# A change to a kernel

A Trainium2 kernel in raw Bass. Each change is traced through the code before it is run; then its result is given, and at the end why.

## The reference

~~~python
import numpy as np
import jax
import jax.numpy as jnp
def _softmax(x, axis=-1):
    return jax.nn.softmax(x, axis=axis)
def _gelu(x):
    return jax.nn.gelu(x, approximate=True)
def _silu(x):
    return jax.nn.silu(x)
def _sigmoid(x):
    return jax.nn.sigmoid(x)
def _layernorm(x, axis=-1, eps=1e-05):
    m = jnp.mean(x, axis=axis, keepdims=True)
    v = jnp.var(x, axis=axis, keepdims=True)
    return (x - m) / jnp.sqrt(v + eps)
def _scatter_add(tgt, idx, src, axis=0):
    return tgt.at[idx].add(src)
def _segment_sum(src, seg, n):
    return jax.ops.segment_sum(src, seg, n)
kernel_name = 'mk_xattn_ffn_d1_seqx_r2_62bb82'
def setup_inputs(seed: int=0):
    np.random.seed(seed)
    _w = jnp.asarray
    def _rec_inputs():
        import jax
        import jax.numpy as jnp
        _rk = jax.random.key(seed)
        x = 7.22e-05 + 1 * jax.random.normal(jax.random.fold_in(_rk, 1), (2, 2048, 512), jnp.float32)
        _lenS = 2048 - jax.random.randint(jax.random.fold_in(_rk, 7), (2,), 0, max(1, 2048 // 4) + 1, jnp.int32)
        _lenS2 = 128 - jax.random.randint(jax.random.fold_in(_rk, 8), (2,), 0, max(1, 128 // 4) + 1, jnp.int32)
        _ctx_1024P = jax.random.normal(jax.random.fold_in(_rk, 11), (2, 16, 512), jnp.float32)
        _ctx_1024c = jax.random.dirichlet(jax.random.fold_in(_rk, 511), 0.3 * jnp.ones((16,), jnp.float32), (2, 128))
        _ctx_1024t = jnp.einsum('bsk,bkd->bsd', _ctx_1024c, _ctx_1024P)
        _ctx_1024t = _ctx_1024t * jax.lax.rsqrt(jnp.mean(jnp.square(_ctx_1024t)) + 1e-12) * 0.953939
        ctx_1024 = 4.13588e-05 + 0.999923 * (_ctx_1024t + 0.3 * jax.random.normal(jax.random.fold_in(_rk, 611), (2, 128, 512), jnp.float32))
        return (x, ctx_1024)
    x, ctx_1024 = _rec_inputs()
    def _L0_xattn_setup():
        import jax, jax.numpy as jnp
        import numpy as np
        EMBED_DIM = 512
        B, QL, KL = (4, 1024, 1024)
        key = jax.random.key(seed)
        k1, k2, k3, k4 = jax.random.split(key, 4)
        hidden_states = jax.random.normal(k1, (B, QL, EMBED_DIM), dtype=jnp.float32)
        decoder_hidden_states = jax.random.normal(k2, (B, KL, EMBED_DIM), dtype=jnp.float32)
        Wq = jax.random.normal(k3, (EMBED_DIM, EMBED_DIM), dtype=jnp.float32) * (1.0 / np.sqrt(EMBED_DIM))
        Wkv = jax.random.normal(k4, (EMBED_DIM, 2 * EMBED_DIM), dtype=jnp.float32) * (1.0 / np.sqrt(EMBED_DIM))
        return {'hidden_states': hidden_states, 'decoder_hidden_states': decoder_hidden_states, 'Wq': Wq, 'Wkv': Wkv}
    _L0_xattn_all = _L0_xattn_setup()
    _L0_xattn_in = {k: v for k, v in _L0_xattn_all.items() if k in ('Wq', 'Wkv')}
    del _L0_xattn_all
    def _L0_ffn_setup():
        import jax, jax.numpy as jnp
        import numpy as np
        BLOCK = 32
        W_BITS = 4
        ACT_BITS = 16
        def act_qdq(x):
            qmax = 2.0 ** (ACT_BITS - 1) - 1.0
            scale = jnp.maximum(jnp.max(jnp.abs(x)) / qmax, 1e-12)
            return jnp.clip(jnp.round(x / scale), -qmax - 1.0, qmax) * scale
        def fixed_qdq_u16(x):
            scale = 1.0 / 65536.0
            return jnp.clip(jnp.round(x / scale), 0.0, 65535.0) * scale
        def lpbq_dequant(w):
            O, I = w.shape
            qmax = 2.0 ** (W_BITS - 1) - 1.0
            wb = w.reshape(O, I // BLOCK, BLOCK)
            s = jnp.maximum(jnp.max(jnp.abs(wb), axis=-1, keepdims=True) / qmax, 1e-12)
            wq = jnp.clip(jnp.round(wb / s), -qmax - 1.0, qmax) * s
            return wq.reshape(O, I)
        key = jax.random.key(seed)
        k1, k2, k3, k4 = jax.random.split(key, 4)
        B, S, H, I = (2, 2048, 512, 1536)
        x = jax.random.normal(k1, (B, S, H), jnp.float32)
        w_gate = jax.random.normal(k2, (I, H), jnp.float32) * 0.02
        w_up = jax.random.normal(k3, (I, H), jnp.float32) * 0.02
        w_down = jax.random.normal(k4, (H, I), jnp.float32) * 0.02
        return {'x': x, 'w_gate': w_gate, 'w_up': w_up, 'w_down': w_down}
    _L0_ffn_all = _L0_ffn_setup()
    _L0_ffn_in = {k: v for k, v in _L0_ffn_all.items() if k in ('w_gate', 'w_up', 'w_down')}
    del _L0_ffn_all
    return {'x': x, 'ctx_1024': ctx_1024, 'L0_xattn_Wq': _L0_xattn_in['Wq'], 'L0_xattn_Wkv': _L0_xattn_in['Wkv'], 'L0_ffn_w_gate': _L0_ffn_in['w_gate'], 'L0_ffn_w_up': _L0_ffn_in['w_up'], 'L0_ffn_w_down': _L0_ffn_in['w_down']}
def reference(x, ctx_1024, L0_xattn_Wq, L0_xattn_Wkv, L0_ffn_w_gate, L0_ffn_w_up, L0_ffn_w_down):
    import jax
    import jax.numpy as jnp
    def _L0_xattn_ref(hidden_states, decoder_hidden_states, Wq, Wkv):
        import jax, jax.numpy as jnp
        import numpy as np
        EMBED_DIM = 512
        B, QL, KL = (4, 1024, 1024)
        d = Wq.shape[0]
        scale = 1.0 / np.sqrt(d)
        query = hidden_states @ Wq
        kv = decoder_hidden_states @ Wkv
        key, value = jnp.split(kv, 2, axis=-1)
        scores = jnp.einsum('bqd,bkd->bqk', query, key) * scale
        w = jax.nn.softmax(scores, axis=-1)
        return jnp.einsum('bqk,bkd->bqd', w, value)
    def _L0_ffn_ref(x, w_gate, w_up, w_down):
        import jax, jax.numpy as jnp
        import numpy as np
        BLOCK = 32
        W_BITS = 4
        ACT_BITS = 16
        def act_qdq(x):
            qmax = 2.0 ** (ACT_BITS - 1) - 1.0
            scale = jnp.maximum(jnp.max(jnp.abs(x)) / qmax, 1e-12)
            return jnp.clip(jnp.round(x / scale), -qmax - 1.0, qmax) * scale
        def fixed_qdq_u16(x):
            scale = 1.0 / 65536.0
            return jnp.clip(jnp.round(x / scale), 0.0, 65535.0) * scale
        def lpbq_dequant(w):
            O, I = w.shape
            qmax = 2.0 ** (W_BITS - 1) - 1.0
            wb = w.reshape(O, I // BLOCK, BLOCK)
            s = jnp.maximum(jnp.max(jnp.abs(wb), axis=-1, keepdims=True) / qmax, 1e-12)
            wq = jnp.clip(jnp.round(wb / s), -qmax - 1.0, qmax) * s
            return wq.reshape(O, I)
        x = act_qdq(x)
        up = act_qdq(x @ lpbq_dequant(w_up).T)
        gate = act_qdq(x @ lpbq_dequant(w_gate).T)
        sig = fixed_qdq_u16(jax.nn.sigmoid(gate))
        gate = act_qdq(gate * sig)
        o = act_qdq(gate * up)
        return o @ lpbq_dequant(w_down).T
    x = x + _L0_xattn_ref(_layernorm(x, axis=-1), ctx_1024, L0_xattn_Wq, L0_xattn_Wkv)
    x = x + _L0_ffn_ref(_layernorm(x, axis=-1), L0_ffn_w_gate, L0_ffn_w_up, L0_ffn_w_down)
    return x
_drawn_inputs = setup_inputs
def setup_inputs(seed=0):
    import zlib
    import numpy as np
    out = dict(_drawn_inputs(seed))
    spreads = {}
    factors = {}
    for name, (base, spread) in spreads.items():
        noise = np.random.default_rng([zlib.crc32(name.encode()), seed]).standard_normal(out[name].shape)
        drawn = base * np.exp(spread * noise) if base else spread * noise
        out[name] = jnp.asarray(drawn.astype(out[name].dtype))
    for name, factor in factors.items():
        out[name] = (out[name] * factor).astype(out[name].dtype)
    return out
~~~

## The kernel

This version passes the check below. Parts that the changes do not touch are left out, as marked.

~~~python
from contextlib import ExitStack
import concourse.bass as bass
from concourse import mybir
P = 128
B, S, D = 2, 2048, 512
KV = 128
I = 1536
T = B * S
EPS = 1e-5
QMAX = 32767.0
TINY = 1e-12
BLK = 32
NG = T // 512
TI = 4
KC = D // P
OC = I // P
UPG = OC // 2
NU = NG * UPG
GPB = NG // B
UW = 1024
NBLK = OC * D // BLK
SCALE = float(D) ** -0.5
ROUND = 12582912.0
PV_LAG = TI + 3
X2_LAG = PV_LAG + 1
H_LAG = X2_LAG + TI + 3
W_SLOT = NG * TI + 4
WTOP = 2048.0
# ... lines 29 to 33 left out
ALU = mybir.AluOpType
ACT = mybir.ActivationFunctionType
AX = mybir.AxisListType
RMAX = bass.bass_isa.ReduceOp.max
def need(eng, sem, value):
    if isinstance(value, int) and value <= 0:
        return
    eng.wait_ge(sem, value)
def build(nc, x, ctx_in, wq_in, wkv_in, wg_in, wu_in, wd_in, out):
    x_v = x.rearrange("b (p j i) d -> b j p (i d)", p=P, j=GPB, i=TI)
    out_v = out.rearrange("b (p j i) d -> b j p (i d)", p=P, j=GPB, i=TI)
    gate_d = nc.dram_tensor("gate_park", [NU, P, UW], F32).ap()
    up_d = nc.dram_tensor("up_park", [NU, P, UW], F32).ap()
    x2_d = nc.dram_tensor("x2_park", [NG, P, TI * D], F32).ap()
    wd_d = nc.dram_tensor("wdown_park", [P, 12288], F16).ap()
    with ExitStack() as stack:
        def sem(name):
            return stack.enter_context(nc.semaphore(name))
        big = stack.enter_context(nc.sbuf_tensor("big", [P, 51200], F32))
        small = stack.enter_context(nc.sbuf_tensor("small", [P, 1840], F32))
        ps = stack.enter_context(nc.psum_tensor("ps", [P, 8, 512], F32))
        def part(start, words):
            return big[:, start:start + words]
        def cut(start, words):
            return small[:, start:start + words]
        X = part(0, 16384).rearrange("p (g i d) -> p g i d", g=NG, i=TI)
        XT = part(0, 16384).bitcast(F16).rearrange("p (g l k t) -> p g l k t", g=NG, l=2, k=KC)
        OT = part(0, 12288).bitcast(F16).rearrange("p (s l c t) -> p s l c t", s=2, l=2, c=OC)
# ... lines 62 to 65 left out
        HT = part(HT0, 16384).rearrange("p (g k t) -> p g k t", g=NG, k=KC)
# ... lines 67 to 69 left out
        KT = part(HT0 + 6144, 1024).rearrange("p (k s) -> p k s", k=KC)
# ... lines 71 to 75 left out
        WG = part(32768, 6144).bitcast(F16).rearrange("p (l k o) -> p l k o", l=2, k=KC)
        WN = part(38912, 6144)
        U0 = 45056
        WU = part(U0, 6144).bitcast(F16).rearrange("p (l k o) -> p l k o", l=2, k=KC)
        WD = part(U0, 6144).bitcast(F16).rearrange("p (l c n) -> p l c n", l=2, c=OC)
        M = part(U0, 1024).rearrange("p (k b s) -> p k b s", k=KC, b=B)
        V = part(U0 + 1024, 1024).bitcast(F16).rearrange("p (l b d) -> p l b d", l=2, b=B)
# ... lines 83 to 87 left out
        Q = part(HT0, 24576).bitcast(I16).rearrange("p (u w) -> p u w", u=NU)
        up_out = part(40960, 2048).rearrange("p (s w) -> p s w", s=2)
        AHEAD = 4
# ... lines 91 to 93 left out
        def gate_in(j, late):
            return sweep_own[:, j] if j < 2 else (sweep_late if late else sweep_early)[:, j - 2]
        def spare(v, k):
            return part((None, 0, 3072, 4096)[v // 12] + 512 * k, 512)
        def sig_int(v):
            return sigq if v % 2 == 0 or v < 12 else spare(v, 0).bitcast(U16)
        def magnitude(v):
            if v < 12:
                return aq[:, v % 2]
            return aq[:, v % 3] if v % 3 < 2 else spare(v, 1).bitcast(I16)
# ... lines 104 to 107 left out
        x2_in = part(43008, 2048).rearrange("p (s w) -> p s w", s=2)
        bn = cut(0, 192).rearrange("p (n s) -> p n s", n=32)
        ve = cut(256, 32)
        rs1 = cut(288, 32)
        nmax = cut(320, 32)
        rsum = cut(352, 32)
        rinv = cut(384, 32)
        negm = cut(416, 32)
        xsum = cut(192, 32)
        ssq = cut(224, 32)
        rs2 = cut(448, 32)
        ve1 = cut(1504, 32)
        smax = cut(480, 32)
        mv = cut(1800, 16).rearrange("p (n s) -> p n s", n=8)
        wmean = cut(1816, 4)
        half = cut(512, 32)
        bmax = cut(544, 192)
        binv = cut(736, 192)
        bscl = cut(928, 192)
        ident = cut(1120, 128)
        squares = cut(1248, 256).bitcast(mybir.dt.bfloat16)
        aq = cut(0, 1024).bitcast(I16).rearrange("p (s w) -> p s w", s=2)
        sigq = cut(1024, 512).bitcast(U16)
        hcol = cut(1544, 32)
        gcol = cut(1544, 48)
        ucol = cut(1592, 48)
        scol = cut(1640, 2)
        ocol = cut(1688, 21)
        sc = cut(1736, 64)
        names = ("hmx hall gmx gall umx uall smx sall omx oall wmx0 wall0 wmx1 wall1 wmx2 wall2 "
                 "pw0 pw1 pw2 rpw xs xinv fg gt gsc grc ginv fu usc uinv ut urc st ssc sinv src su ot osc "
# ... lines 139 to 161 left out
        g_st = [sem("g_st0"), sem("g_st1")]
        u_mm, u_ev, u_mx = sem("u_mm"), sem("u_ev"), sem("u_mx")
        u_st = [sem("u_st0"), sem("u_st1")]
        g_ld = [sem(f"g_ld{j}") for j in range(6)]
        sinv_d, gs_d, si_d = sem("sinv_d"), sem("gs_d"), sem("si_d")
        ginv_d, q_d, aq_d, sig_d, r_d, a_mx, b_d = (sem(n) for n in
                                                  ("ginv_d", "q_d", "aq_d", "sig_d", "r_d", "a_mx", "b_d"))
        uinv_d, au_d, ag_d, pu_d, po_d, o_mx = (sem(n) for n in ("uinv_d", "au_d", "ag_d", "pu_d", "po_d", "o_mx"))
        r5_ld = [sem(f"r5_ld{s}") for s in range(6)]
        r6_ld = [sem(f"r6_ld{s}") for s in range(4)]
# ... lines 172 to 176 left out
        def batch(g):
            return g // GPB
        @block.sync
        def _(sp):
# ... lines 181 to 197 left out
            def park_gate(g):
                for n in range(UPG):
                    sp.wait_ge(g_ev, g * UPG + n + 1)
                    sp.dma_start(gate_d[g * UPG + n], gate_out[:, n % 2]).then_inc(g_st[n % 2], 16)
# ... lines 202 to 210 left out
            def fetch_gate(v, j, late):
                need(sp, a_mx, v - 5)
                sp.dma_start(gate_in(j, late), gate_d[v]).then_inc(g_ld[j], 16)
# ... lines 214 to 218 left out
            def park_up(n, s):
                sp.wait_ge(u_ev, n + 1)
                sp.dma_start(up_d[n], up_out[:, s]).then_inc(u_st[s], 16)
            def group_a(g, last_late):
                for n in range(UPG):
                    park_up(g * UPG + n, n % 2)
                    for k in (2 * n + AHEAD, 2 * n + AHEAD + 1):
                        fetch_gate(12 * g + k, k % 6, last_late and k >= 12)
# ... lines 227 to 232 left out
            with nc.sync.Fori(1, 2) as g:
                group_a(g, False)
            group_a(2, True)
            for n in range(UPG):
                park_up(3 * UPG + n, n % 2)
                for k in (2 * n + AHEAD, 2 * n + AHEAD + 1):
                    if k < 12:
                        fetch_gate(36 + k, k % 6, True)
            with nc.sync.Fori(4, 6) as g:
                for n in range(UPG):
# ... lines 243 to 251 left out
            with nc.sync.Fori(1, NU // 6) as t:
                for s in range(6):
                    sp.wait_ge(o_mx, 6 * t + s - 5)
                    sp.dma_start(ring5[:, s], up_d[6 * t + s]).then_inc(r5_ld[s], 16)
            sp.wait_ge(wd_st, 16)
# ... lines 257 to 263 left out
            sp.wait_ge(x2_st, 16 * NG)
            sp.wait_ge(o_mx, NU)
            def fetch_x2(g, r):
                sp.dma_start(x2_in[:, r], x2_d[g, :, r * UW:(r + 1) * UW]).then_inc(x2_ld[r], 16)
            def store_out(b, j, g, r):
                sp.wait_ge(fin_d, 2 * g + r + 1)
                sp.dma_start(out_v[b, j, :, r * UW:(r + 1) * UW], x2_in[:, r]).then_inc(out_st[r], 16)
            def fetch_up(n, s):
                sp.wait_ge(uq_d, n - 3)
                sp.dma_start(ring6[:, s], up_d[n]).then_inc(r6_ld[s], 16)
# ... lines 274 to 305 left out
        def _(pool):
            nc.gpsimd.memset(half, -0.5).then_inc(half_d, 1)
            pool.wait_ge(half_d, 1)
            def rstd1(g):
                r = rs1[:, TI * g:TI * g + TI]
                pool.wait_ge(ve1_d, g + 1)
                nc.gpsimd.tensor_tensor(r, ve1[:, TI * g:TI * g + TI], half[:, TI * g:TI * g + TI],
                                        ALU.pow).then_inc(rs1_d, 1)
                pool.wait_ge(rs1_d, 2 * g + 1)
                nc.gpsimd.tensor_scalar(r, r, SCALE, 1.0, ALU.mult, ALU.mult).then_inc(rs1_d, 1)
            for g in range(2):
                rstd1(g)
            def all_max(k, src, dst):
                pool.wait_ge(col_max, k + 1)
                nc.gpsimd.partition_all_reduce(col[dst], col[src], P, RMAX).then_inc(col_all, 1)
            def quant_weights(at, blocks, base):
                w = WN[:, bass.ds(at * blocks * BLK, blocks * BLK)]
                wb = w.rearrange("p (n e) -> p n e", e=BLK)
                inv = binv[:, bass.ds(at * blocks, blocks)].unsqueeze(2).to_broadcast([P, blocks, BLK])
                scl = bscl[:, bass.ds(at * blocks, blocks)].unsqueeze(2).to_broadcast([P, blocks, BLK])
                nc.gpsimd.tensor_tensor(wb, wb, inv, ALU.mult).then_inc(w_inv, 1)
                pool.wait_ge(w_inv, base + at + 1)
                nc.gpsimd.tensor_scalar(w, w, ROUND, 1.0, ALU.add, ALU.mult).then_inc(w_rnd, 1)
                pool.wait_ge(w_rnd, 2 * base + 2 * at + 1)
                nc.gpsimd.tensor_scalar(w, w, -ROUND, 1.0, ALU.add, ALU.mult).then_inc(w_rnd, 1)
                pool.wait_ge(w_rnd, 2 * base + 2 * at + 2)
                nc.gpsimd.tensor_tensor(wb, wb, scl, ALU.mult).then_inc(w_deq, 1)
            def normalise(g):
                c = bass.ds(TI * g, TI)
                pool.wait_ge(ve2_d, g + 1)
                nc.gpsimd.tensor_tensor(rs2[:, c], ve[:, c], half[:, c], ALU.pow).then_inc(rs2_d, 1)
                pool.wait_ge(rs2_d, g + 1)
                for i in range(TI):
                    need(pool, ht_mm, TI * g + i - 3)
                    nc.gpsimd.tensor_scalar(h2[:, i], X[:, g, i], negm[:, bass.ds(TI * g + i, 1)],
                                            rs2[:, bass.ds(TI * g + i, 1)], ALU.add, ALU.mult).then_inc(h2_d, 1)
            all_max(0, "wmx0", "wall0")
            all_max(1, "vmx", "vall")
            pool.wait_ge(w_blk, 1)
            quant_weights(0, NBLK // 8, 0)
            rstd1(2)
            for at in (1, 2):
                quant_weights(at, NBLK // 8, 0)
            rstd1(3)
            for g in range(NG):
                normalise(g)
                if g < 4:
                    rstd1(g + 4)
                if g < 5:
                    quant_weights(g + 3, NBLK // 8, 0)
            all_max(2, "hmx", "hall")
            all_max(3, "wmx1", "wall1")
            pool.wait_ge(w_blk, 2)
            quant_weights(0, NBLK, 8)
            all_max(4, "wmx2", "wall2")
            pool.wait_ge(w_blk, 3)
            quant_weights(0, NBLK, 9)
            all_max(5, "gmx", "gall")
            pool.wait_ge(ginv_d, 1)
            pool.wait_ge(wd_st, 16)
            for s in range(2):
                pool.wait_ge(g_st[s], 16 * NU // 2)
            def gate_int(v):
                pool.wait_ge(g_ld[v % 6], 16 * (v // 6) + 16)
                if v >= 40:
                    pool.wait_ge(a_mx, 36)
                nc.gpsimd.tensor_scalar(Q[:, v], gate_in(v % 6, v >= 36), col["ginv"], 1.0,
                                        ALU.mult, ALU.mult).then_inc(q_d, 1)
            for v in range(NU):
                gate_int(v)
            all_max(6, "smx", "sall")
            pool.wait_ge(sinv_d, 1)
            pool.wait_ge(u_mm, 3 * UPG)
            for v in range(1, NU, 2):
                need(pool, b_d, v - 3)
                nc.gpsimd.tensor_scalar(gate_s[:, v // 2 % 2], Q[:, v], col["sinv"], 1.0,
                                        ALU.mult, ALU.mult).then_inc(gs_d, 1)
                pool.wait_ge(sig_d, NU + v + 1)
                nc.gpsimd.tensor_scalar(gate_in(v % 6, True).bitcast(I32), gate_in(v % 6, True), 65536.0, 1.0,
                                        ALU.mult, ALU.mult).then_inc(si_d, 1)
            all_max(7, "umx", "uall")
            pool.wait_ge(uinv_d, 1)
            for s in range(2):
                pool.wait_ge(u_st[s], 16 * NU // 2)
            for n in range(0, NU, 4):
                pool.wait_ge(r5_ld[n % 6], 16 * (n // 6) + 16)
                need(pool, o_mx, n - 3)
                nc.gpsimd.tensor_scalar(qa5[:, 0], ring5[:, n % 6], col["uinv"], 1.0, ALU.mult, ALU.mult).then_inc(pu_d, 1)
            all_max(8, "omx", "oall")
        @block.tensor
        def _(pe):
            def turn(dst, src):
                return nc.tensor.transpose(dst, src, ident)
            pe.wait_ge(consts, 4)
            pe.wait_ge(ctx_ld, 16)
            for b in range(B):
                for k in range(KC):
                    mm = turn(ps[:, b, k * P:(k + 1) * P], ctx_sb[:, b, k * P:(k + 1) * P])
                mm.then_inc(pro_mm, 1)
            pe.wait_ge(wq_ld, 16)
            for k in range(KC):
                for m in range(KC):
                    mm = turn(ps[:, 4 + k, m * P:(m + 1) * P], wq[:, k, m * P:(m + 1) * P])
                mm.then_inc(pro_mm, 1)
            pe.wait_ge(wk_ld, 16)
            pe.wait_ge(pro_ev, 2)
            for m in range(KC):
                for k in range(KC):
                    mm = nc.tensor.matmul(ps[:, 2 + m // 2, (m % 2) * 256:(m % 2) * 256 + 256],
                                          wkv[:, k, m * P:(m + 1) * P],
                                          ctxT[:, k].rearrange("p b s -> p (b s)"), start=(k == 0), stop=(k == KC - 1))
                if m % 2:
                    mm.then_inc(pro_mm, 1)
            def value(b):
                for k in range(KC):
                    mm = nc.tensor.matmul(ps[:, 4 + b], ctxT[:, k, b], wkv[:, k, D:2 * D],
                                          start=(k == 0), stop=(k == KC - 1))
                mm.then_inc(pro_mm, 1)
            pe.wait_ge(wv_ld, 16)
            pe.wait_ge(pro_ev, 6)
            value(0)
            pe.wait_ge(pro_ev, 8)
            pe.wait_ge(pro_c, 1)
            for h in range(KC):
                for m in range(KC):
                    mm = nc.tensor.matmul(ps[:, 6 + h // 2, (h % 2) * 256:(h % 2) * 256 + 256],
                                          wqT[:, m, h * P:(h + 1) * P], KT[:, m],
                                          start=(m == 0), stop=(m == KC - 1))
                if h % 2:
                    mm.then_inc(pro_mm, 1)
            value(1)
            NT = NG * TI
            def turn_x(n):
                if n % TI == 0:
                    pe.wait_ge(x_ld[n // TI], 16)
                need(pe, xt_ev, n - 1)
                for k in range(KC):
                    mm = turn(ps[:, n % 2, k * P:(k + 1) * P], X[:, n // TI, n % TI, k * P:(k + 1) * P])
                mm.then_inc(xt_mm, 1)
            def scores(n):
                g, i = n // TI, n % TI
                if i == 0:
                    need(pe, exp_d, TI * (g - 1))
                pe.wait_ge(xt_ev, n + 1)
                for k in range(KC):
                    mm = nc.tensor.matmul(ps[:, 2 + g % 2, i * P:(i + 1) * P], xTs[:, n % 2, k], M[:, k, batch(g)],
                                          start=(k == 0), stop=(k == KC - 1))
                mm.then_inc(sc_mm, 1)
            def turn_p(g):
                need(pe, plo_d, g)
                for i in range(TI):
                    pe.wait_ge(exp_d, TI * g + i + 1)
                    mm = turn(ps[:, 4, i * P:(i + 1) * P], Pe[:, i])
                mm.then_inc(pt_mm, 1)
            def attend(n):
                if n == 0:
                    pe.wait_ge(v_d, 2)
                pe.wait_ge(plo_d, n // TI + 1)
                need(pe, x2_d_s, n - 1)
                for a, b in ((0, 0), (0, 1), (1, 0)):
                    mm = nc.tensor.matmul(ps[:, 5 + n % 2], PTs[:, n // TI % 2, a, n % TI], V[:, b, batch(n // TI)],
                                          start=(a + b == 0), stop=(a == 1))
                mm.then_inc(av_mm, 1)
            def turn_h(n):
                need(pe, ht_ev, n)
                pe.wait_ge(h2_d, n + 1)
                for k in range(KC):
                    mm = turn(ps[:, 7, k * P:(k + 1) * P], h2[:, n % 4, k * P:(k + 1) * P])
                mm.then_inc(ht_mm, 1)
            def turn_weights(m, c, bank, gap):
                if c == 0:
                    pe.wait_ge(w_deq, 8 + m)
                if c >= gap:
                    pe.wait_ge(wt_lo, m * OC + c - gap + 1)
                for k in range(KC):
                    at = k * I + c * P if m == 2 else c * D + k * P
                    mm = turn(ps[:, bank, k * P:(k + 1) * P], WN[:, at:at + P])
                mm.then_inc(wt_mm, 1)
            turn_x(0)
            pe.wait_ge(pro_ev, 12)
            for n in range(NT + H_LAG + 1):
                if n + 1 < NT:
                    turn_x(n + 1)
                if n % TI == 2 and TI <= n < NT + TI:
                    turn_p(n // TI - 1)
                if n < NT:
                    scores(n)
                if PV_LAG <= n < NT + PV_LAG:
                    attend(n - PV_LAG)
                if W_SLOT <= n < W_SLOT + OC:
                    if n == W_SLOT:
                        pe.wait_ge(xt_ev, NT)
                        pe.wait_ge(exp_d, NT)
                    turn_weights(0, n - W_SLOT, n % 4, 4)
                if H_LAG <= n < NT + H_LAG:
                    turn_h(n - H_LAG)
            def unit(w, g, n, done):
                for j in range(2):
                    o = (2 * n + j) * P
                    for k in range(KC):
                        if done is g_mm and isinstance(g, int) and g + n + j == 0:
                            pe.wait_ge(hlo_d, k + 1)
                        for a, b in ((0, 0), (1, 0), (0, 1)):
                            mm = nc.tensor.matmul(ps[:, 2 * (n % 2) + j], w[:, a, k, o:o + P], XT[:, g, b, k],
                                                  start=(k == 0 and a + b == 0), stop=(k == KC - 1 and b == 1))
                mm.then_inc(done, 1)
            def product(w, g, mm_sem, ev_sem, turned=None):
                for n in range(UPG):
                    need(pe, ev_sem, g * UPG + n - 1)
                    unit(w, g, n, mm_sem)
                    if turned is not None:
                        for c in (2 * n, 2 * n + 1):
                            turn_weights(turned, c, 4 + c % 4, 4)
            def gate(g, turned=None):
                if not (isinstance(g, int) and g == 0):
                    pe.wait_ge(hlo_d, g + KC)
                product(WG, g, g_mm, g_ev, turned)
            pe.wait_ge(wt_lo, OC)
            gate(0)
            with nc.tensor.Fori(1, 3) as g:
                gate(g)
            gate(3, 1)
            with nc.tensor.Fori(4, 6) as g:
                gate(g)
            gate(6, 2)
            gate(7)
            pe.wait_ge(wt_lo, 2 * OC)
            pe.wait_ge(g_ev, NU)
            product(WU, 0, u_mm, u_ev)
            with nc.tensor.Fori(1, NG) as g:
                product(WU, g, u_mm, u_ev)
            def down(g, s):
                need(pe, fin_d, 2 * g - 2)
                for n in range(UPG):
                    if s == 0 and isinstance(g, int) and 2 * n == OC // 2:
                        pe.wait_ge(wd_ld[1], 16)
                    pe.wait_ge(olo_d, g * UPG + n + 1)
                    for i in range(TI):
                        for c in (2 * n, 2 * n + 1):
                            for a, b in ((0, 0), (0, 1), (1, 0)):
                                mm = nc.tensor.matmul(ps[:, 4 * s + i], OT[:, s, a, c, i * P:(i + 1) * P], WD[:, b, c],
                                                      start=(c == 0 and a + b == 0), stop=(c == OC - 1 and a == 1))
                        if n == UPG - 1 and i % 2:
                            mm.then_inc(dn_mm, 1)
            pe.wait_ge(wd_ld[0], 16)
            pe.wait_ge(u_ev, NU)
            down(0, 0)
            down(1, 1)
            with nc.tensor.Fori(1, NG // 2) as t:
                for s in range(2):
                    down(2 * t + s, s)
        @block.scalar
        def _(act):
            def copy(dst, src):
                return nc.scalar.activation(dst, src, ACT.Copy)
            for b in range(B):
                act.wait_ge(pro_mm, b + 1)
                copy(ctxT[:, :, b], ps[:, b].rearrange("p (k s) -> p k s", k=KC)).then_inc(pro_ev, 1)
            for k in range(KC):
                act.wait_ge(pro_mm, k + 3)
                copy(wqT[:, :, k * P:(k + 1) * P], ps[:, 4 + k].rearrange("p (m s) -> p m s", m=KC)).then_inc(pro_ev, 1)
            for m in range(2):
                act.wait_ge(pro_mm, m + 7)
                copy(KT[:, 2 * m:2 * m + 2], ps[:, 2 + m].rearrange("p (k s) -> p k s", k=2)).then_inc(pro_ev, 1)
            act.wait_ge(pro_mm, 9)
            copy(Vf[:, 0], ps[:, 4]).then_inc(pro_ev, 1)
            for m in range(2):
                act.wait_ge(pro_mm, m + 10)
                copy(M[:, 2 * m:2 * m + 2].rearrange("p k b s -> p k (b s)"),
                     ps[:, 6 + m].rearrange("p (k s) -> p k s", k=2)).then_inc(pro_ev, 1)
            act.wait_ge(pro_mm, 12)
            copy(Vf[:, 1], ps[:, 5]).then_inc(pro_ev, 1)
            NT = NG * TI
            def take_xT(n):
                act.wait_ge(xt_mm, n + 1)
                need(act, sc_mm, n - 1)
                copy(xTs[:, n % 2], ps[:, n % 2].rearrange("p (k t) -> p k t", k=KC)).then_inc(xt_ev, 1)
            def exps(n):
                g, i = n // TI, n % TI
                act.wait_ge(nmax_d, g + 1)
                need(act, pt_mm, g)
                nc.scalar.activation(Pe[:, i], ps[:, 2 + g % 2, i * P:(i + 1) * P], ACT.Exp, bias=nmax[:, n:n + 1],
                                     scale=rs1[:, n:n + 1], accum_out=rsum[:, n:n + 1]).then_inc(exp_d, 1)
            def take_pT(g):
                act.wait_ge(pt_mm, g + 1)
                need(act, av_mm, TI * (g - 1))
                copy(PTs[:, g % 2, 0], ps[:, 4].rearrange("p (i t) -> p i t", i=TI)).then_inc(pt_ev, 1)
            def spread(n):
                act.wait_ge(negm_d, n + 1)
                need(act, ssq_d, n)
                nc.scalar.activation(squares, X[:, n // TI, n % TI], ACT.Square, bias=negm[:, n:n + 1],
                                     accum_out=ssq[:, n:n + 1]).then_inc(ssq_d, 1)
            def take_hT(n):
                act.wait_ge(ht_mm, n + 1)
                t = (n % TI) * P
                copy(HT[:, n // TI, :, t:t + P], ps[:, 7].rearrange("p (k t) -> p k t", k=KC)).then_inc(ht_ev, 1)
            def weights_hi(m, c, bank):
                act.wait_ge(wt_mm, m * OC + c + 1)
                src = ps[:, bank]
                if m == 2:
                    dst = wd_prep[:, 0, c]
                else:
                    dst = (WG, WU)[m][:, 0, :, c * P:(c + 1) * P]
                    src = src.rearrange("p (k o) -> p k o", k=KC)
                copy(dst, src).then_inc(wt_hi, 1)
            take_xT(0)
            for n in range(NT + H_LAG + 2):
                if n + 1 < NT:
                    take_xT(n + 1)
                if H_LAG < n <= NT + H_LAG:
                    take_hT(n - H_LAG - 1)
                if n % TI == 1 and TI <= n < NT + TI:
                    for i in (2, 3):
                        exps(n - 1 - TI + i)
                if X2_LAG < n <= NT + X2_LAG:
                    spread(n - X2_LAG - 1)
                if W_SLOT < n <= W_SLOT + OC:
                    weights_hi(0, n - W_SLOT - 1, (n - 1) % 4)
                if n % TI == 0 and TI <= n < NT + TI:
                    for i in (0, 1):
                        exps(n - TI + i)
                if n % TI == 2 and TI <= n < NT + TI:
                    take_pT(n // TI - 1)
            act.wait_ge(xinv_d, 1)
            for k in range(KC):
                nc.scalar.activation(hq[:, 0, k * 512:(k + 1) * 512], HT[:, 0, k], ACT.Copy,
                                     scale=col["xinv"]).then_inc(hq_d, 1)
            def h_int(g):
                need(act, hlo_d, g + KC - 2 if g > 1 else 0)
                nc.scalar.activation(hq[:, g % 2], HT[:, g].rearrange("p k t -> p (k t)"), ACT.Copy,
                                     scale=col["xinv"]).then_inc(hq_d, 1)
            h_int(1)
            def take_gate(g, turned=None):
                for n in range(UPG):
                    act.wait_ge(g_mm, g * UPG + n + 1)
                    need(act, g_mx, g * UPG + n - 1)
                    if not (isinstance(g, int) and g == 0 and n < 2):
                        act.wait_ge(g_st[n % 2], 16 * (g * (UPG // 2) + n // 2))
                    copy(gate_out[:, n % 2], ps[:, 2 * (n % 2):2 * (n % 2) + 2].rearrange("p b w -> p (b w)")).then_inc(g_ev, 1)
                    if isinstance(g, int) and g == 0 and n + 2 < NG:
                        h_int(n + 2)
                    if turned is not None:
                        for c in (2 * n, 2 * n + 1):
                            weights_hi(turned, c, 4 + c % 4)
            take_gate(0)
            with nc.scalar.Fori(1, 3) as g:
                take_gate(g)
            take_gate(3, 1)
            with nc.scalar.Fori(4, 6) as g:
                take_gate(g)
            take_gate(6, 2)
            take_gate(7)
            def take_up(n, s, first):
                act.wait_ge(u_mm, n + 1)
                if not first:
                    act.wait_ge(u_mx, n - 1)
                    act.wait_ge(u_st[s], 8 * (n - s))
                copy(up_out[:, s], ps[:, 2 * s:2 * s + 2].rearrange("p b w -> p (b w)")).then_inc(u_ev, 1)
            def sweep_a(v):
                act.wait_ge(g_ld[v % 6], 16 * (v // 6) + 16)
                need(act, a_mx, v - 1 if v < 14 else v - 2)
                nc.scalar.activation(magnitude(v), gate_in(v % 6, v >= 36), ACT.Abs, scale=col["ginv"]).then_inc(aq_d, 1)
            def sigmoid(v):
                act.wait_ge(q_d, v + 1)
                act.wait_ge(aq_d, v + 1)
                nc.scalar.activation(gate_in(v % 6, v >= 36), Q[:, v], ACT.Sigmoid, scale=col["gsc"]).then_inc(sig_d, 1)
            def sweep_b(g, k):
                v = 12 * (g - 4) + k
                if isinstance(g, int) and g == 4 and k < 6:
                    act.wait_ge(a_mx, NU - 5 + k)
                else:
                    act.wait_ge(b_d, v - 5)
                nc.scalar.activation(gate_in(k % 6, True), Q[:, v], ACT.Sigmoid, scale=col["gsc"]).then_inc(sig_d, 1)
            def group_b(g):
                for n in range(UPG):
                    sweep_b(g, 2 * n)
                    sweep_b(g, 2 * n + 1)
                    if not (isinstance(g, int) and g == 4 and n == 0):
                        take_up(g * UPG + n, n % 2, False)
            act.wait_ge(wt_lo, 3 * OC)
            take_up(0, 0, True)
            act.wait_ge(ginv_d, 1)
            sweep_a(0)
            for n in range(NU // 2):
                sigmoid(2 * n)
                sweep_a(2 * n + 1)
                take_up(n + 1, (n + 1) % 2, n == 0)
                sigmoid(2 * n + 1)
                if n < NU // 2 - 1:
                    sweep_a(2 * n + 2)
            group_b(4)
            with nc.scalar.Fori(5, NG) as g:
                group_b(g)
            def act_magnitude(n, s):
                nc.scalar.activation(qb5[:, s], Q[:, n], ACT.Abs).then_inc(ag_d, 1)
            act.wait_ge(b_d, NU)
            for n in range(1, 4):
                act_magnitude(n, n)
            act.wait_ge(uinv_d, 1)
            for s in range(2):
                act.wait_ge(u_st[s], 16 * NU // 2)
            def magnitudes(t, k):
                s = k % 6
                n = 12 * t + k
                act.wait_ge(r5_ld[s], 16 * (2 * t + k // 6) + 16)
                need(act, o_mx, n - 3)
                nc.scalar.activation(qa5[:, k % 4], ring5[:, s], ACT.Abs, scale=col["uinv"]).then_inc(au_d, 1)
                if not (isinstance(t, int) and k < 4):
                    act_magnitude(n, k % 4)
            for k in range(12):
                if k % 4:
                    magnitudes(0, k)
            with nc.scalar.Fori(1, 4) as t:
                for k in range(12):
                    if k % 4:
                        magnitudes(t, k)
            def up_int(t, k):
                s = k % 4
                n = 12 * t + k
                act.wait_ge(r6_ld[s], 16 * (3 * t + k // 4) + 16)
                need(act, oq_d, n - 1)
                nc.scalar.activation(qa[:, k % 2], ring6[:, s], ACT.Copy, scale=col["uinv"]).then_inc(uq_d, 1)
            act.wait_ge(o_mx, NU)
            for k in range(12):
                up_int(0, k)
            with nc.scalar.Fori(1, 4) as t:
                for k in range(12):
                    up_int(t, k)
        @block.vector
        def _(dve):
            count = [0]
            def linked(ins):
                count[0] += 1
                ins.then_inc(link, 1)
                dve.wait_ge(link, count[0])
            def scalar2(dst, src, s1, s2, op0=ALU.mult, op1=ALU.mult):
                linked(nc.vector.tensor_scalar(dst, src, s1, s2, op0, op1))
            step, lane, same = (bmax[:, 32 * k:32 * k + 32] for k in range(3))
            linked(nc.vector.memset(ident, 0.0))
            linked(nc.vector.memset(step[:, 0:1], 0.0))
            for w in (1, 2, 4, 8, 16):
                scalar2(step[:, w:2 * w], step[:, 0:w], float(w), 1.0, ALU.add, ALU.mult)
            linked(nc.vector.transpose(lane, step))
            linked(nc.vector.tensor_tensor(same, step, lane, ALU.is_equal))
            for q in range(4):
                r = slice(32 * q, 32 * q + 32)
                nc.vector.tensor_copy(ident[r, r], same[r]).then_inc(consts, 1)
            linked(nc.vector.memset(scol, 0.0))
            linked(nc.vector.memset(ocol, 0.0))
            def block_max(at, parts, ready):
                n = NBLK // parts
                dve.wait_ge(ready, 16)
                return nc.vector.tensor_reduce(bmax[:, at * n:(at + 1) * n],
                                               WN[:, at * n * BLK:(at + 1) * n * BLK].rearrange("p (n e) -> p n e", e=BLK),
                                               AX.X, ALU.max, apply_absolute_value=True)
            def block_scales(m):
                scalar2(bscl, bmax, 1.0 / 7.0, TINY, ALU.mult, ALU.max)
                linked(nc.vector.reciprocal(binv, bscl))
                nc.vector.tensor_reduce(col[f"wmx{m}"], bscl, AX.X, ALU.max).then_inc(col_max, 1)
            def power_of_two(power, inv, whole):
                linked(nc.vector.tensor_scalar(col[inv].bitcast(I32), col[whole].bitcast(I32), 0x7F800000, None,
                                               ALU.bitwise_and))
                scalar2(col[power], col[inv], 1.0 / WTOP, 1.0)
                linked(nc.vector.reciprocal(col[inv], col[power]))
            def common_scale(m, k):
                dve.wait_ge(col_all, k + 1)
                power_of_two(f"pw{m}", "rpw", f"wall{m}")
                nc.vector.tensor_scalar(bscl, bscl, col["rpw"], None, ALU.mult).then_inc(w_blk, 1)
            NT = NG * TI
            def stats1(n):
                if n % TI == 0:
                    dve.wait_ge(x_ld[n // TI], 16)
                nc.vector.bn_stats(bn[:, n], X[:, n // TI, n % TI]).then_inc(bn1_d, 1)
            def var1(g):
                dve.wait_ge(bn1_d, TI * g + TI)
                for i in range(TI):
                    nc.vector.bn_aggr(mv[:, i], bn[:, TI * g + i]).then_inc(mv1_d, 1)
                dve.wait_ge(mv1_d, TI * g + TI)
                nc.vector.tensor_scalar(ve1[:, TI * g:TI * g + TI], mv[:, 0:TI, 1], EPS, None,
                                        ALU.add).then_inc(ve1_d, 1)
            def score_max(g):
                c = slice(TI * g, TI * g + TI)
                dve.wait_ge(sc_mm, TI * g + TI)
                nc.vector.tensor_reduce(smax[:, c], ps[:, 2 + g % 2].rearrange("p (i s) -> p i s", i=TI), AX.X,
                                        ALU.max).then_inc(smax_d, 1)
                dve.wait_ge(smax_d, g + 1)
                dve.wait_ge(rs1_d, 2 * g + 2)
                nc.vector.scalar_tensor_tensor(nmax[:, c], smax[:, c], -1.0, rs1[:, c], ALU.mult,
                                               ALU.mult).then_inc(nmax_d, 1)
            def residual(n):
                g, i = n // TI, n % TI
                if i == 0:
                    dve.wait_ge(exp_d, TI * g + TI)
                    r = rinv[:, n:n + TI]
                    nc.vector.reciprocal(r, rsum[:, n:n + TI]).then_inc(rinv_d, 1)
                    dve.wait_ge(rinv_d, 2 * g + 1)
                    nc.vector.tensor_scalar(r, r, col["vs"], None, ALU.mult).then_inc(rinv_d, 1)
                    dve.wait_ge(rinv_d, 2 * g + 2)
                dve.wait_ge(av_mm, n + 1)
                nc.vector.scalar_tensor_tensor(X[:, g, i], ps[:, 5 + n % 2], rinv[:, n:n + 1], X[:, g, i],
                                               ALU.mult, ALU.add, accum_out=xsum[:, n:n + 1]).then_inc(x2_d_s, 1)
            def p_lo(g):
                dve.wait_ge(pt_ev, g + 1)
                nc.vector.tensor_tensor(PTs[:, g % 2, 1], ps[:, 4].rearrange("p (i t) -> p i t", i=TI), PTs[:, g % 2, 0],
                                        ALU.subtract).then_inc(plo_d, 1)
            def mean2(n):
                dve.wait_ge(x2_d_s, n + 1)
                nc.vector.tensor_scalar(negm[:, n:n + 1], xsum[:, n:n + 1], -1.0 / D, None, ALU.mult).then_inc(negm_d, 1)
            def var2(g):
                c = slice(TI * g, TI * g + TI)
                dve.wait_ge(ssq_d, TI * g + TI)
                nc.vector.tensor_scalar(ve[:, c], ssq[:, c], 1.0 / D, EPS, ALU.mult, ALU.add).then_inc(ve2_d, 1)
            def h_max(n):
                dve.wait_ge(ht_ev, n + 1)
                t = (n % TI) * P
                nc.vector.tensor_reduce(hcol[:, n:n + 1], HT[:, n // TI, :, t:t + P], AX.XY, ALU.max,
                                        apply_absolute_value=True).then_inc(hcol_d, 1)
            def weights_lo(m, c, bank):
                dve.wait_ge(wt_hi, m * OC + c + 1)
                src = ps[:, bank]
                if m == 2:
                    hi, lo = wd_prep[:, 0, c], wd_prep[:, 1, c]
                else:
                    hi, lo = ((WG, WU)[m][:, l, :, c * P:(c + 1) * P] for l in range(2))
                    src = src.rearrange("p (k o) -> p k o", k=KC)
                nc.vector.tensor_tensor(lo, src, hi, ALU.subtract).then_inc(wt_lo, 1)
# ... lines 832 to 842 left out
            for n in range(NT + H_LAG + 2):
# ... lines 844 to 861 left out
                if n == 0:
                    dve.wait_ge(pro_ev, 12)
                    nc.vector.tensor_reduce(col["vmx"], Vf, AX.XY, ALU.max, apply_absolute_value=True).then_inc(col_max, 1)
                if n == 2:
                    dve.wait_ge(col_all, 2)
# ... lines 867 to 876 left out
            def quant_scale(scale, inv, tmp, rec, whole, factor):
                scalar2(col[tmp], col[whole], factor, 1.0 / QMAX)
                scalar2(col[scale], col[tmp], TINY, None, ALU.max, ALU.bypass)
                linked(nc.vector.reciprocal(col[rec], col[scale]))
                return nc.vector.tensor_scalar(col[inv], col[rec], factor, None, ALU.mult)
# ... lines 882 to 894 left out
            def split_h(g):
                hi, lo = (XT[:, g, l].rearrange("p k t -> p (k t)") for l in range(2))
                dve.wait_ge(hq_d, g + KC)
                nc.vector.tensor_copy(hi, hq[:, g % 2]).then_inc(hhi_d, 1)
                dve.wait_ge(hhi_d, g + KC)
                nc.vector.tensor_tensor(lo, hq[:, g % 2], hi, ALU.subtract).then_inc(hlo_d, 1)
            split_h(1)
            scalar2(col["fg"], col["xs"], col["pw0"], 1.0)
            def gate_max(g, turned=None, units=range(UPG)):
                for n in units:
                    dve.wait_ge(g_ev, g * UPG + n + 1)
                    nc.vector.tensor_reduce(gcol[:, bass.ds(g * UPG + n, 1)], gate_out[:, n % 2], AX.X, ALU.max,
                                            apply_absolute_value=True).then_inc(g_mx, 1)
                    if isinstance(g, int) and g == 0 and n + 2 < NG:
                        split_h(n + 2)
                    if turned is not None:
                        for c in (2 * n, 2 * n + 1):
                            weights_lo(turned, c, 4 + c % 4)
# ... lines 913 to 932 left out
            def up_max(n, s):
                dve.wait_ge(u_ev, n + 1)
                nc.vector.tensor_reduce(ucol[:, bass.ds(n, 1)], up_out[:, s], AX.X, ALU.max,
                                        apply_absolute_value=True).then_inc(u_mx, 1)
            def round_sig(dst, src):
                nc.vector.tensor_scalar(dst, src, 65536.0, 65535.0, ALU.mult, ALU.min).then_inc(r_d, 1)
            def round_a(v):
                dve.wait_ge(sig_d, v + 1)
                need(dve, a_mx, v - 1 if v > 12 else v)
                round_sig(sig_int(v), gate_in(v % 6, v >= 36))
            def act_max(v):
                dve.wait_ge(aq_d, v + 1)
                dve.wait_ge(r_d, v + 1)
                s = v % 2
                nc.vector.tensor_tensor_reduce(gate_in(v % 6, v >= 36), magnitude(v), sig_int(v), 1.0, scol[:, s:s + 1],
                                               ALU.mult, ALU.max, scol[:, s:s + 1]).then_inc(a_mx, 1)
            def act_int(m):
                v = 2 * m
                dve.wait_ge(r_d, NU + m + 1)
                nc.vector.scalar_tensor_tensor(Q[:, v], Q[:, v], col["sinv"], sigq, ALU.mult, ALU.mult).then_inc(b_d, 1)
            def act_int_odd(m, j, s):
                v = 2 * m + 1
                dve.wait_ge(gs_d, m + 1)
                dve.wait_ge(si_d, m + 1)
                nc.vector.scalar_tensor_tensor(Q[:, v], gate_in(j, True).bitcast(I32), 65535.0, gate_s[:, s],
                                               ALU.min, ALU.mult).then_inc(b_d, 1)
            def group_b(g):
                for n in range(UPG):
                    v = 12 * (g - 4) + 2 * n
                    dve.wait_ge(sig_d, NU + v + 1)
                    need(dve, b_d, v - 1)
                    round_sig(sigq, gate_in(2 * n % 6, True))
                    if not (isinstance(g, int) and g == 4 and n == 0):
                        up_max(g * UPG + n - 1, (n - 1) % 2)
                    act_int(6 * (g - 4) + n)
                    act_int_odd(6 * (g - 4) + n, (2 * n + 1) % 6, n % 2)
# ... lines 969 to 993 left out
            def o_max(t, k):
                n = 12 * t + k
                if k % 4 == 0:
# ... lines 997 to 1000 left out
                    nc.vector.tensor_reduce(ocol[:, 9 + m:10 + m], ring5[:, k % 6], AX.X, ALU.max,
                                            apply_absolute_value=True).then_inc(o_mx, 1)
                    return
                m = 3 * (n // 4) + k % 4 - 1
# ... lines 1005 to 1007 left out
                nc.vector.tensor_tensor_reduce(ring5[:, k % 6], qa5[:, k % 4], qb5[:, k % 4], 1.0, ocol[:, c:c + 1], ALU.mult,
                                               ALU.max, ocol[:, c:c + 1]).then_inc(o_mx, 1)
            for t in range(4):
                for k in range(12):
                    o_max(t, k)
            dve.wait_ge(o_mx, NU)
            nc.vector.tensor_reduce(col["omx"], ocol, AX.X, ALU.max).then_inc(col_max, 1)
            dve.wait_ge(col_all, 9)
# ... lines 1016 to 1031 left out
            def finish(g, s):
                for r in range(2):
                    dve.wait_ge(dn_mm, 2 * g + r + 1)
                    dve.wait_ge(x2_ld[r], 16 * g + 16)
                    nc.vector.scalar_tensor_tensor(x2_in[:, r], ps[:, 4 * s + 2 * r:4 * s + 2 * r + 2].rearrange("p b w -> p (b w)"),
                                                   col["fin"], x2_in[:, r], ALU.mult, ALU.add).then_inc(fin_d, 1)
# ... lines 1038 to 1050 left out
_INS = ['x', 'ctx_1024', 'L0_xattn_Wq', 'L0_xattn_Wkv', 'L0_ffn_w_gate', 'L0_ffn_w_up', 'L0_ffn_w_down']
_OUTS = [((B, S, D), 'float32')]
def kernel(**inputs):
# ... lines 1054 to 1059 left out
    for name in _INS:
        a = _np.ascontiguousarray(inputs[name])
        arrays[f"in_{name}_dram"] = a
        args.append(nc.dram_tensor(f"in_{name}_dram", a.shape, _mybir.dt.from_np(a.dtype), kind="ExternalInput").ap())
    for i, (shape, dtype) in enumerate(_OUTS):
        dt = _mybir.dt.from_np(_np.dtype(dtype))
        args.append(nc.dram_tensor(f"out_{i}_dram", shape, dt, kind="ExternalOutput").ap())
# ... lines 1067 to 1071 left out
~~~

## The check

Each version is built for the chip and then run in the instruction-level simulator with its race detector on. The run must end, and the outputs must be finite and agree with the reference within bounds. A version can fail by a data race, a semaphore race, a deadlock, NaN or inf, wrong values, a read of memory that it has not written, or a refusal by the build. The simulator fills memory that was never written with NaN and refuses most reads of bytes that still belong to an earlier tile.

## Change 1, to the kernel above

~~~diff
--- before.py
+++ after.py
@@ -520,6 +520,10 @@
                 if not (isinstance(g, int) and g == 0):
                     pe.wait_ge(hlo_d, g + KC)
                 product(WG, g, g_mm, g_ev, turned)
+            def keep_warm(count):
+                for _ in range(count):
+                    nc.tensor.matmul(ps[:, 4, 0:P], ident, ident, start=True, stop=True)
+            keep_warm(14)
             pe.wait_ge(wt_lo, OC)
             gate(0)
             with nc.tensor.Fori(1, 3) as g:
@@ -547,8 +551,10 @@
                                                       start=(c == 0 and a + b == 0), stop=(c == OC - 1 and a == 1))
                         if n == UPG - 1 and i % 2:
                             mm.then_inc(dn_mm, 1)
+            pe.wait_ge(u_ev, NU)
+            pe.wait_ge(o_mx, NU)
+            keep_warm(14)
             pe.wait_ge(wd_ld[0], 16)
-            pe.wait_ge(u_ev, NU)
             down(0, 0)
             down(1, 1)
             with nc.tensor.Fori(1, NG // 2) as t:
~~~

### Trace

1. Hunk 1 defines `keep_warm(count)`: `count` matmuls into `ps[:, 4, 0:P]` (bank 4, columns 0 to 127, all four quadrants), both operands `ident`, start and stop set, no semaphore. It calls `keep_warm(14)` before `pe.wait_ge(wt_lo, OC)`. Hunk 2 moves `pe.wait_ge(u_ev, NU)` ahead of `wd_ld[0]`, adds `pe.wait_ge(o_mx, NU)`, and calls `keep_warm(14)` again before `down(0, 0)`.

2. Operands. `ident = cut(1120, 128)` is fp32 [128,128], 512 bytes of output per partition in one bank. It was written by the `consts` copies, and the PE waited `consts` at 4 at its start. Shapes and memories are legal for a matmul.

3. Who else uses bank 4 around the first call? In the attention phase `turn_p(g)` writes `ps[:, 4, ...]`; ScalarE's `take_pT` copies bank 4 (`pt_ev`); VectorE's `p_lo` reads bank 4 and posts `plo_d`. The last is g = 7. Has the PE seen `plo_d` at 8? `attend(n)` waits `plo_d >= n // TI + 1`; for n = 31 that is 8. This runs at loop index 31 + PV_LAG = 38, before the loop ends at 32 + H_LAG. `p_lo` itself waited `pt_ev`, so both readers of bank 4 have finished. Weight turns for m = 0 use bank `n % 4`, so banks 0 to 3. Bank 4 is free at the first call.

4. After the first call: `gate(0)` uses banks `2 * (n % 2) + j`, 0 to 3. `gate(3, 1)` calls `turn_weights(1, c, 4 + c % 4, 4)`, writing bank 4 from the same TensorE queue; MATMULs complete in program order by the Trainium skill's TensorE page. Transposes overwrite, and the readers wait `wt_mm`, posted after them. That use closes.

5. Is `ident` still intact at the first call? `cut(1120,128)` covers words 1120 to 1247. Overlays: `sigq = cut(1024, 512)` covers 1024 to 1535, so it overwrites `ident`; `aq` covers 0 to 1023. `sigq` is written in the gate sweep by `round_a`, after all gate products. `turn_weights` for m = 2 still needs `ident` in `gate(6, 2)`, so the passing code holds it until then. The first call reads valid data.

6. Second call: `ident` now lies under `sigq`. Who writes `sigq` last? `group_b` does `round_sig(sigq, ...)` as U16 up to v = 46, and `act_int` reads it. Is that ordered before the PE's read? The PE waits `o_mx >= 48`. `o_mx` is posted by VectorE after `group_b`, on the same queue; the last `act_int` waits `r_d >= NU + m + 1`, and ScalarE's magnitudes wait `b_d >= NU` before `ag_d`, which `o_max` presumably uses (its waits are partly left out). So the writes to `sigq` are ordered by then.

7. What values are there? `sigq` holds U16 pairs: 1024 per partition over 512 fp32 words. Read as fp32, a word takes its high half as sign, exponent and top mantissa. Values are sigmoid times 65536, clipped at 65535, for gate values. A high half in 0x7F80 to 0x7FFF (32640 to 32767) or 0xFF80 to 0xFFFF (65408 to 65535) is an fp32 inf or NaN. Sigmoid of a gate near zero sits around 32768, so 32640 to 32767 means sigmoid between 0.49805 and 0.49998, gate between about -0.0078 and 0. With the gate's spread near 0.02 * sqrt(512) = 0.45, that is about 0.7 percent of the elements.

8. How many words does the PE read? 128 partitions by 128 words is 16384 high halves, so about 113 are expected NaN or inf patterns. The matmul then multiplies NaN operands and writes NaN into bank 4, columns 0 to 127.

9. Could `ident` be rewritten by something after `group_b`? Printed `small` overlays past 1024 show only `sigq`, `squares` (1248 on) and columns. Final-phase `o_int` is partly left out, but writes through `qb` and OT rather than back to an identity.

10. Does the NaN reach the output? `down(1, 1)` writes banks 4 to 7 with `start` on c = 0, which overwrites bank 4 in all 512 columns, so `out` would stay finite. The reference comparison would not see it. The check, however, covers NaN on the way: a matmul that reads non-finite numbers.

11. Bank 4 at the second call: readers of bank 4 were `weights_hi`/`weights_lo` for m = 2, closed as ScalarE waits `wt_lo >= 3 * OC` before `take_up(0)`, and the PE waits `u_ev >= 48`. No collision. Deadlock: does `o_mx` at 48 depend on the PE? It needs `u_st` and `b_d`, all upstream of `down`; `wd_ld` is loaded independently of `down`. No cycle.

12. Ranking: races, hang and legality close. The remaining fault is certain on every schedule: the second `keep_warm` reads quantised sigmoid halves as fp32, some of which are NaN. The forecast is NaN on the way.

Verdict before the run: it produces NaN or inf (chance of passing: 14 in 100).

### Result

The version produced NaN or inf.

~~~text
NonfiniteError: small has 141 nan elements, 0.860595703125%
~~~

## Trying a fix

Steps 7 and 8 found it. The message's 141 NaN elements in `small` are 0.8606 percent of the 128 by 128 words of `ident`, near the predicted 113. The second call needs finite operands; `WD`, awaited through `wd_ld[0]`, supplies them.

~~~diff
--- before.py
+++ after.py
@@ -521,8 +521,8 @@
                     pe.wait_ge(hlo_d, g + KC)
                 product(WG, g, g_mm, g_ev, turned)
-            def keep_warm(count):
+            def keep_warm(count, operand):
                 for _ in range(count):
-                    nc.tensor.matmul(ps[:, 4, 0:P], ident, ident, start=True, stop=True)
-            keep_warm(14)
+                    nc.tensor.matmul(ps[:, 4, 0:P], operand, operand, start=True, stop=True)
+            keep_warm(14, ident)
             pe.wait_ge(wt_lo, OC)
             gate(0)
@@ -554,6 +554,6 @@
             pe.wait_ge(u_ev, NU)
             pe.wait_ge(o_mx, NU)
-            keep_warm(14)
             pe.wait_ge(wd_ld[0], 16)
+            keep_warm(14, WD[:, 0, 0, 0:P])
             down(0, 0)
             down(1, 1)
~~~

`down(0, 0)` reads `WD[:, b, 0]` after the same wait, so the new operand has landed and is finite fp16; its products fit fp32. Bank 4 is still free, and `down(1, 1)` starts it afresh. Moving the wait ahead of the 14 matmuls adds no dependency. The remaining risk is a second fault hidden behind the NaN, for instance around bank 4, which the printed waits appear to order. Chance of passing: 91 in 100.

The patched version passed the check.

The run confirms that the second `keep_warm` no longer reads the overwritten words; the patched version was not run on a chip. The patch cures the fault and keeps both calls of 14 matmuls. It gives up the warm-up during the wait for `wd_ld[0]`. "Moving the wait ahead of the 14 matmuls adds no dependency" is false for those matmuls: they now wait for that load; `down(0, 0)` already did. The lines that load `WD` and post `wd_ld` are left out, so the claim that the new operand has landed rests on the read of the same words in `down(0, 0)` and on the pass.

## Why change 1 failed

The simulator objects to NaN in the bytes that a matmul reads, even if the product is discarded; the rule comes from the message, which names the operand's buffer and not `out`. Before the change, the last printed reader of `ident` was `turn_weights` for m = 2 in `gate(6, 2)`, ahead of the sweep that writes `sigq`, so the shared words were never read as an identity again.

On a chip only scratch would be spoiled. Nothing printed reads bank 4 between the call and `down(1, 1)`, whose first matmul has `start` and covers 512 columns; the PSUM page of the Trainium skill says that such a matmul overwrites. So only the checker objects (chip not run).

The trace in hindsight. The forecast was right. Step 5 decided it by finding that `sigq` covers `ident`; step 7 gave the bit patterns and step 8 the 16384 words. Step 9's list of overlays past 1024 is incomplete: `bscl = cut(928, 192)` ends at word 1119, just before `ident`, and `ve1 = cut(1504, 32)` lies beyond it, so nothing changes. Step 8's "about 113" counts NaN or inf and is a rough estimate. Step 6 adds a guess ("presumably uses") about waits in `o_max` that are left out, but does not need it: the last `act_int` waits on `r_d` for every write to `sigq`, and VectorE passes that wait before it posts any `o_mx`. Step 9 calls `o_int` partly left out, but no line of it is printed, so what it says of its writes is a guess; the message settles that NaN patterns were there. Step 11's claim that `wd_ld` "is loaded independently" also rests on lines that are left out. Step 10's statement, that the check covers a NaN that never reaches `out`, is confirmed by the message naming `small`. The patched version's pass agrees with steps 3, 4 and 11, which found bank 4 free and no cycle of waits.

To carry over. When a change reads a constant such as an identity again late in a kernel, check every overlay of its words for writes since its last use, and what those bits mean in the dtype of the new read, even if the result is discarded.
